# A change to a kernel

A Trainium2 kernel in raw Bass. Each change is traced through the code before it is run; then its result is given, and at the end why.

## The inputs

The reference program's inputs, by name, type and shape:

~~~text
dense_ctx: float32 [512, 16]
ids: int32 [512, 64]
tbl_0: float32 [1000, 16]
tbl_1: float32 [1250, 16]
tbl_2: float32 [125000, 16]
tbl_3: float32 [1000, 16]
tbl_4: float32 [12500, 16]
tbl_5: float32 [125000, 16]
tbl_6: float32 [1250, 16]
tbl_7: float32 [125000, 16]
tbl_8: float32 [125000, 16]
tbl_9: float32 [125000, 16]
tbl_10: float32 [12500, 16]
tbl_11: float32 [1000, 16]
tbl_12: float32 [125000, 16]
tbl_13: float32 [125000, 16]
tbl_14: float32 [125000, 16]
tbl_15: float32 [1000, 16]
tbl_16: float32 [12500, 16]
tbl_17: float32 [125000, 16]
tbl_18: float32 [1250, 16]
tbl_19: float32 [1250, 16]
tbl_20: float32 [1250, 16]
tbl_21: float32 [125000, 16]
tbl_22: float32 [1000, 16]
tbl_23: float32 [125000, 16]
tbl_24: float32 [125000, 16]
tbl_25: float32 [1250, 16]
tbl_26: float32 [125000, 16]
tbl_27: float32 [1250, 16]
tbl_28: float32 [1250, 16]
tbl_29: float32 [12500, 16]
tbl_30: float32 [12500, 16]
tbl_31: float32 [12500, 16]
tbl_32: float32 [12500, 16]
tbl_33: float32 [125000, 16]
tbl_34: float32 [12500, 16]
tbl_35: float32 [12500, 16]
tbl_36: float32 [1000, 16]
tbl_37: float32 [1250, 16]
tbl_38: float32 [1000, 16]
tbl_39: float32 [12500, 16]
tbl_40: float32 [1000, 16]
tbl_41: float32 [1250, 16]
tbl_42: float32 [1250, 16]
tbl_43: float32 [1000, 16]
tbl_44: float32 [1250, 16]
tbl_45: float32 [1250, 16]
tbl_46: float32 [12500, 16]
tbl_47: float32 [12500, 16]
tbl_48: float32 [1250, 16]
tbl_49: float32 [1000, 16]
tbl_50: float32 [1000, 16]
tbl_51: float32 [12500, 16]
tbl_52: float32 [12500, 16]
tbl_53: float32 [1000, 16]
tbl_54: float32 [1000, 16]
tbl_55: float32 [1000, 16]
tbl_56: float32 [1000, 16]
tbl_57: float32 [1250, 16]
tbl_58: float32 [1000, 16]
tbl_59: float32 [1000, 16]
tbl_60: float32 [1250, 16]
tbl_61: float32 [1250, 16]
tbl_62: float32 [1250, 16]
tbl_63: float32 [1250, 16]
W_top1: float32 [400, 512]
b_top1: float32 [512]
W_top2: float32 [512, 256]
b_top2: float32 [256]
W_top3: float32 [256, 1]
L0_rec_W0: float32 [128, 4096]
L0_rec_b0: float32 [128]
L0_rec_W1: float32 [128, 8192]
L0_rec_b1: float32 [128]
L0_rec_W2: float32 [128, 8192]
L0_rec_b2: float32 [128]
~~~

## The kernel

This version passes the check below. Parts that the changes do not touch are left out, as marked.

~~~python
from contextlib import ExitStack
import numpy as np
import concourse.bass as bass
from concourse import mybir
F32 = mybir.dt.float32
F32R = mybir.dt.float32r
I32 = mybir.dt.int32
ALU = mybir.AluOpType
ACT = mybir.ActivationFunctionType
AX = mybir.AxisListType
P = 128
BATCH, FIELDS, EMBED, HID, DENSE = 512, 64, 16, 128, 16
COLS = 512
CHUNK_B = COLS // EMBED
CHUNKS = BATCH // CHUNK_B
HALF_B = CHUNK_B // 2
SHIFTS = 8
PAIR_SHIFTS = 4
QUAD = 4
GROUP_B = P // EMBED
BLOCKS = CHUNK_B // GROUP_B
X0_ROWS = 3 * FIELDS
X1_ROWS = HID + SHIFTS
L2_GROUPS = SHIFTS * SHIFTS // QUAD // QUAD
GROUPS = 1 + L2_GROUPS
ALL_GROUPS = CHUNKS * GROUPS
SPLIT_UNITS = 3
L1_SPLIT = SPLIT_UNITS * QUAD
L2_SPLIT = L2_GROUPS * SPLIT_UNITS * QUAD
SPLIT_TILES = L1_SPLIT + L2_SPLIT
L1_PLAIN, L2_PLAIN = QUAD, L2_GROUPS * QUAD
Z_SLOT = {0: 0, 1: 1, 3: 2}
SPLIT_SLOT = {1: 0, 3: 1, 2: 2}
L1_PAIR = {1: 0, 0: 1, 2: 2, 3: 3}
COPIES = PAIR_SHIFTS + SHIFTS
LAND_SLOTS = 3
LANDED = 2 * 16
W2_PART = 16
F_BLOCK = 8
HALF_BLOCKS = FIELDS // F_BLOCK
GRAM_BLOCKS = 2 * HALF_BLOCKS
PLAIN_BLOCKS = W2_PART // F_BLOCK
TOP1, TOP2 = 512, 256
def is_plain(k):
    return k % HALF_BLOCKS < PLAIN_BLOCKS
def splits_before(k):
    return sum(not is_plain(n) for n in range(k))
class Chunk:
    def __init__(self, n, r):
        self.n, self.r = n, r
        self.par = r % 2
    def plus(self, k):
        return Chunk(self.n, self.r + k)
    def is_(self, number):
        return isinstance(self.n, int) and 2 * self.n + self.r == number
    def count(self, per_chunk, more=0):
        if isinstance(self.n, int):
            return per_chunk * (2 * self.n + self.r) + more
        return self.n * (2 * per_chunk) + (per_chunk * self.r + more)
    def turn(self, per_turn, more=0):
        if isinstance(self.n, int):
            return per_turn * (self.n + self.r // 2) + more
        return self.n * per_turn + (per_turn * (self.r // 2) + more)
class Group:
    def __init__(self, chunk, j, k=None):
        self.chunk, self.j, self.k = chunk, j, k
        self.is_first = chunk.is_(0) and j == -1
    def count(self, per_group, more=0):
        return self.chunk.count(GROUPS * per_group, per_group * (1 + self.j) + more)
    def copies(self, more=0):
        return self.chunk.count(COPIES, PAIR_SHIFTS + self.k + more)
    def land_slot(self, n):
        return (PAIR_SHIFTS + self.k + n) % LAND_SLOTS
    def landed(self, n):
        return self.chunk.count(LANDED * COPIES // LAND_SLOTS, LANDED * ((PAIR_SHIFTS + self.k + n) // LAND_SLOTS + 1))
def layer1_group(c):
    if c.is_(0):
        return Group(c, -1, -PAIR_SHIFTS)
    if c.is_(1):
        return Group(c.plus(-1), 0, 0)
    return Group(c.plus(-1), 2, 4)
def layer2_group(c, i):
    if c.is_(0):
        return Group(c, i + 1, PAIR_SHIFTS + 2 * i)
    if i < 2 or c.is_(CHUNKS - 1):
        return Group(c, i, 2 * i)
    return Group(c, i + 1, PAIR_SHIFTS + 2 * i)
def build(nc, ids, field_info, tables, dense, w0a, w0b, w0a_split, w0b_split, w1, w1_split, w2, bias, wt1, wt1d, bt1, wt2, bt2, wt3, ident, mask, out):
    x0_scratch = nc.dram_tensor("x0_scratch", (CHUNKS, X0_ROWS, COLS), F32, kind="Internal").ap()
    x1_scratch = nc.dram_tensor("x1_scratch", (CHUNKS, X1_ROWS, COLS), F32, kind="Internal").ap()
    gram_scratch = nc.dram_tensor("gram_scratch", (HID, 2 * CHUNKS, FIELDS, HALF_B), F32, kind="Internal").ap()
    with ExitStack() as ctx:
        def sb(name, shape, dt=F32):
            return ctx.enter_context(nc.sbuf_tensor(name, shape, dt))
        def ps(name, shape):
            return ctx.enter_context(nc.psum_tensor(name, shape, F32))
        def sem(name):
            return ctx.enter_context(nc.semaphore(name))
        def sb_twice(name, other, shape):
            with nc.sbuf_tensor(other, shape, F32) as whole:
                pass
            return ctx.enter_context(nc.sbuf_tensor(name, shape, F32R)), whole
        rows = sb("rows", [P, CHUNKS * HALF_B], I32)
# ... lines 104 to 112 left out
        bt1_sb = sb("bt1_sb", [P, TOP1 // P])
        bt2_sb = sb("bt2_sb", [P, TOP2 // P])
        ident_sb = sb("ident_sb", [P, P])
        mask_sb = sb("mask_sb", [P, GROUP_B])
        emb = sb("emb", [P, 2, HALF_B * EMBED])
        x0_shift = sb("x0_shift", [P, 2, SHIFTS, COLS])
        land = sb("land", [P, LAND_SLOTS, COLS])
# ... lines 120 to 123 left out
        x1 = sb("x1", [P, COLS])
        x2 = sb("x2", [P, COLS])
        x2t = sb("x2t", [P, COLS])
        blocks = sb("blocks", [P, 2, GROUP_B, FIELDS])
        gram = sb("gram", [P, FIELDS, HALF_B])
        sums = sb("sums", [P, 3, BATCH])
        work = gram[:, :, :].rearrange("p f b -> p (f b)")
# ... lines 131 to 139 left out
        def gram_view(b):
            return b.rearrange("p q (h n) -> p (q h) n", h=CHUNKS // QUAD).rearrange("p c (f b) -> p c f b", f=F_BLOCK)
        gram_buffers = [gram_view(b) for b in (z[:, 0], z[:, 1], z[:, 2], x0_shift[:, 1, 0:QUAD], x0_shift[:, 1, QUAD:])]
        GRAM_BUFFERS = len(gram_buffers)
        gram_hi, gram_lo = ([gram_view(b[:, slot]) for slot in range(len(SPLIT_SLOT))] for b in (z_hi, z_lo))
        GRAM_SLOTS = len(gram_hi)
# ... lines 146 to 150 left out
        z_ps = ps("z_ps", [P, 2, COLS])
        turn_gram_ps = ps("turn_gram_ps", [P, COLS])
        x0t_ps = ps("x0t_ps", [P, 2 * BLOCKS, FIELDS])
        ids_in, const_in, w0_in, w1_in, w1_split_in, top_in = (sem(s) for s in ("ids_in", "const_in", "w0_in", "w1_in", "w1_split_in", "top_in"))
        wt2_in = sem("wt2_in")
        w2_in = [sem(f"w2_in_{k}") for k in range(FIELDS // W2_PART)]
        w2_rounded, w2_split = sem("w2_rounded"), sem("w2_split")
# ... lines 158 to 166 left out
        x1_stored, gram_stored = sem("x1_stored"), sem("gram_stored")
# ... lines 168 to 177 left out
        x2_turned, x0_turned, gram_done = (sem(s) for s in ("x2_turned", "x0_turned", "gram_done"))
        x1_ready, x2_ready, x2t_ready, gram_staged = (sem(s) for s in ("x1_ready", "x2_ready", "x2t_ready", "gram_staged"))
        sum1_ready, sum2_ready, sum3_ready, block_ready = (sem(s) for s in ("sum1_ready", "sum2_ready", "sum3_ready", "block_ready"))
# ... lines 181 to 188 left out
            def at(*offsets):
                return [x if isinstance(x, int) else sp.compute_val(x) for x in offsets]
            def wait_all(*waits):
                for s, value in [(s, at(value)[0]) for s, value in waits]:
                    sp.wait_ge(s, value)
                sp.sem_inc(sp_passed, 1)
# ... lines 195 to 204 left out
            def store_x0(c):
                offsets = at(*(c.count(X0_ROWS * COLS, s * (COLS // 2)) for s in range(2)))
                wait_all((gathered[c.par], c.turn(16 * HALF_B, 16 * HALF_B)))
                for s in range(2):
                    src = emb[s * FIELDS:(s + 1) * FIELDS, c.par, :].rearrange("p (r n) -> p r n", r=1)
                    dst = bass.AP(x0_scratch.tensor, offsets[s],
                                  [[COLS, FIELDS], [FIELDS * COLS, 3], [1, COLS // 2]])
                    sp.dma_start(dst, src.to_broadcast([FIELDS, 3, COLS // 2])).then_inc(x0_stored[c.par], 16)
            def load_copies(c, first, end, loaded, *waits):
                offset, = at(c.count(X0_ROWS * COLS, first * SHIFTS * COLS))
                wait_all(*waits)
                sp.dma_start(x0_shift[:, c.par, first:end], bass.AP(
                    x0_scratch.tensor, offset,
                    [[COLS, P], [SHIFTS * COLS, end - first], [1, COLS]])).then_inc(loaded[c.par], 16)
            def load_x0(c):
                waits = [(x0_stored[c.par], c.turn(32, 32))]
                if not (c.is_(0) or c.is_(1)):
                    waits.append((halves_formed, Group(c.plus(-2), 4).count(2, 2)))
                load_copies(c, 1, 5, x0_loaded, *waits)
            def load_x0_rest(c):
                load_copies(c, 5, SHIFTS, x0_rest_loaded)
            def load_x0_base(c):
                if c.is_(0) or c.is_(1):
                    load_copies(c, 0, 1, x0_rest_loaded)
                else:
                    load_copies(c, 0, 1, x0_rest_loaded,
                                (x0_turned, c.count(1, -1)))
# ... lines 232 to 244 left out
            def store_x1(c):
                offsets = at(c.count(X1_ROWS * COLS), c.count(X1_ROWS * COLS, HID * COLS))
                wait_all((x1_ready, c.count(1, 1)))
                for offset, n in zip(offsets, (HID, SHIFTS)):
                    sp.dma_start(bass.AP(x1_scratch.tensor, offset, [[COLS, n], [1, COLS]]),
                                 x1[0:n, :]).then_inc(x1_stored, 16)
            def load_shift(c, i):
                g, n = layer2_group(c, i // 2), i % 2
                offset, = at(c.count(X1_ROWS * COLS, i * COLS))
                waits = [(copied, g.copies(n - LAND_SLOTS + 1))]
                if i == 0:
                    waits.append((x1_stored, c.count(32, 32)))
                wait_all(*waits)
                sp.dma_start(land[:, g.land_slot(n), :], bass.AP(
                    x1_scratch.tensor, offset, [[COLS, P], [1, COLS]])).then_inc(landed[g.land_slot(n)], LANDED)
            def store_gram(c, half):
                offset, = at(c.count(2 * FIELDS * HALF_B, half * FIELDS * HALF_B))
                wait_all((gram_staged, c.count(BLOCKS, 2 * half + 2)))
                sp.dma_start(bass.AP(gram_scratch.tensor, offset,
                                     [[2 * CHUNKS * FIELDS * HALF_B, HID], [1, FIELDS * HALF_B]]),
                             gram[:, :, :].rearrange("p f b -> p (f b)")).then_inc(gram_stored, 16)
            def round_(c, near_end=False):
                prev, nxt = c.plus(-1), c.plus(1)
                load_x0(nxt)
                load_x0_rest(nxt)
                load_pair(nxt, 0)
                load_pair(nxt, 1)
                load_x0_base(nxt)
                if not c.is_(1):
                    store_gram(c.plus(-2), 1)
                load_pair(nxt, 2)
                load_pair(nxt, 3)
                for i in range(4, SHIFTS):
                    load_shift(c, i)
                store_gram(prev, 0)
                store_x1(nxt)
                for i in range(LAND_SLOTS):
                    load_shift(nxt, i)
                load_shift(nxt, 3)
                if not near_end:
                    store_x0(c.plus(2))
# ... lines 286 to 326 left out
            def load_gram(k):
                half, fb = k // HALF_BLOCKS, k % HALF_BLOCKS
                sp.dma_start(gram_buffers[k % GRAM_BUFFERS].rearrange("p c f b -> p c (f b)"), bass.AP(
                    gram_scratch.tensor, (half * CHUNKS * FIELDS + fb * F_BLOCK) * HALF_B,
                    [[2 * CHUNKS * FIELDS * HALF_B, HID], [FIELDS * HALF_B, CHUNKS], [1, F_BLOCK * HALF_B]],
                )).then_inc(gram_loaded[k % GRAM_BUFFERS], 16)
            def reload_gram(k):
                old = k - GRAM_BUFFERS
                if is_plain(old):
                    sp.wait_ge(gram_used, old + 1)
                else:
                    sp.wait_ge(gram_split, splits_before(old) + 1)
                load_gram(k)
            def load_w2(part, groups_used):
                sp.wait_ge(used, Group(end, groups_used).count(4))
                sp.dma_start(w2_parts[part], w2[:, part * W2_PART:(part + 1) * W2_PART, :]).then_inc(w2_in[part], 16)
# ... lines 343 to 375 left out
            def begin_gathers(c):
                pool.wait_ge(rows_copied, c.count(1, 1))
                pool.sem_inc(gather_begun, 1)
            def gather(c, js):
                for j in js:
                    pool.indirect_dma_start(
                        out=emb[:, c.par, j * EMBED:(j + 1) * EMBED], out_offset=None, in_=tables,
                        in_offset=bass.IndirectOffsetOnAxis(ap=rows_chunk[:, c.par, j:j + 1], axis=0),
                    ).then_inc(gathered[c.par], 16)
            def low_part(g, pos):
                slot = SPLIT_SLOT[pos]
                pool.wait_ge(rounded, g.count(2, (pos + 1) // 2))
                pool.tensor_tensor(z_lo[:, slot], z[:, Z_SLOT[pos]], z_hi[:, slot].bitcast(F32),
                                   ALU.subtract).then_inc(subtracted, 1)
            def round_(c, look_up=True, groups=GROUPS):
                done = 0
                for j in range(groups):
                    for pos in (1, 3):
                        low_part(Group(c, j), pos)
                        if look_up and done == 0:
                            begin_gathers(c.plus(2))
                        if look_up:
                            upto = -(-HALF_B * (2 * j + pos // 2 + 1) // (2 * groups))
                            gather(c.plus(2), range(done, upto))
                            done = upto
# ... lines 401 to 410 left out
        def _(dve):
            dve.wait_ge(ids_in, 32)
            for part, cols in enumerate((slice(0, 2 * HALF_B), slice(2 * HALF_B, CHUNKS * HALF_B))):
# ... lines 414 to 419 left out
                dve.wait_ge(rows_step, step + 3)
                dve.tensor_scalar(rows[:, cols], ids_tmp[:, cols], info_sb[:, 2:3], None, ALU.add).then_inc(rows_ready, 1)
            dve.wait_ge(w0_in, 64)
            w0_flat = w0_sb[:, :, :].rearrange("p t o -> p (t o)")
            dve.tensor_tensor(w_whole[:, 0:L1_SPLIT, :], w_whole[:, 0:L1_SPLIT, :], w0b_split_stage, ALU.add).then_inc(w0_summed, 1)
            dve.tensor_tensor(w0_flat, w0_flat, w0b_stage, ALU.add).then_inc(w0_summed, 1)
            def split_weights(step, tiles):
                dve.wait_ge(w_rounded, step)
                dve.tensor_tensor(w_lo[:, tiles, :], w_whole[:, tiles, :], w_hi[:, tiles, :].bitcast(F32),
                                  ALU.subtract).then_inc(w_split, 1)
            split_weights(1, slice(0, L1_SPLIT))
            split_weights(2, slice(L1_SPLIT, SPLIT_TILES))
            dve.wait_ge(const_in, 48)
            dve.tensor_scalar(bias3_sb[:, :], bias_sb[:, 2:3], float(EMBED), None, ALU.mult).then_inc(bias3_ready, 1)
            dve.wait_ge(w0_summed, 2)
            def times(bank, tiles, x0_tiles):
                return operand[bank][:, :].rearrange("p (q n) -> p q n", q=1).to_broadcast([P, tiles, COLS]), x0_tiles
            def form(g, pos, bank, x0_tiles):
                if not g.is_first:
                    if pos == 0:
                        dve.wait_ge(used, g.count(4, -3))
                    else:
                        dve.wait_ge(subtracted, g.count(2, -2 + (pos + 1) // 2))
                dve.tensor_tensor(z[:, Z_SLOT[pos]], *times(bank, QUAD, x0_tiles), ALU.mult).then_inc(formed, 1)
            def form_half(g, half, bank, x0_tiles):
                if not g.is_first or half:
                    dve.wait_ge(halves_split, g.count(2, half))
                dve.tensor_tensor(z_ps[:, :, :], *times(bank, 2, x0_tiles), ALU.mult).then_inc(halves_formed, 1)
            def split_half(g, half):
                dve.wait_ge(halves_rounded, g.count(2, half + 1))
                tiles = slice(2 * half, 2 * half + 2)
                dve.tensor_tensor(z_lo[:, SPLIT_SLOT[2], tiles], z_ps[:, :, :],
                                  z_hi[:, SPLIT_SLOT[2], tiles].bitcast(F32), ALU.subtract).then_inc(halves_split, 1)
            def layer1(c, pos, half=None):
                g, pair = layer1_group(c), L1_PAIR[pos]
                if half != 1:
                    dve.wait_ge(copied, g.copies(pair + 1))
                if pair == 0:
                    dve.wait_ge(x0_loaded[c.par], c.turn(16, 16))
                if half is None:
                    form(g, pos, pair % 2, x0_shift[:, c.par, 1:5])
                else:
                    form_half(g, half, pair % 2, x0_shift[:, c.par, 1 + 2 * half:3 + 2 * half])
            def layer2(c, i, pos, half=None):
                g = layer2_group(c, i)
                if pos in (1, 2) and half != 1:
                    dve.wait_ge(copied, g.copies(pos // 2 + 1))
                if i == 0 and pos == 1:
                    dve.wait_ge(x0_rest_loaded[c.par], c.turn(32, 32))
                tile = QUAD * (pos % 2)
                if half is None:
                    form(g, pos, pos // 2, x0_shift[:, c.par, tile:tile + QUAD])
                else:
                    form_half(g, half, pos // 2, x0_shift[:, c.par, tile + 2 * half:tile + 2 * half + 2])
            def form_block(c, b):
                if b == 0:
                    dve.wait_ge(x0_turned, c.count(1, 1))
                if not (c.is_(0) and b < 2):
                    dve.wait_ge(gram_done, c.count(BLOCKS, b - 1))
                dve.tensor_tensor(
                    blocks[:, b % 2], x0t_ps[:, b:b + 1, :].to_broadcast([P, GROUP_B, FIELDS]),
                    mask_sb[:, :].rearrange("p (b f) -> p b f", f=1).to_broadcast([P, GROUP_B, FIELDS]),
                    ALU.mult).then_inc(block_ready, 1)
            def sum1(c):
                dve.wait_ge(x1_ready, c.count(1, 1))
                dve.tensor_reduce(sums[:, 0, bass.ds(c.count(CHUNK_B), CHUNK_B)],
                                  x1[:, :].rearrange("p (b d) -> p b d", d=EMBED), AX.X, ALU.add).then_inc(sum1_ready, 1)
            def sum2(c):
                dve.wait_ge(x2_ready, c.count(1, 1))
                dve.tensor_reduce(sums[:, 1, bass.ds(c.count(CHUNK_B), CHUNK_B)],
                                  x2[:, :].rearrange("p (b d) -> p b d", d=EMBED), AX.X, ALU.add).then_inc(sum2_ready, 1)
            def layer2_middle(c, i):
                layer2(c, i, 2, half=0)
                layer2(c, i, 3)
                split_half(layer2_group(c, i), 0)
                layer2(c, i, 2, half=1)
            def layer1_middle(c):
                layer1(c, 2, half=0)
                layer1(c, 3)
                split_half(layer1_group(c), 0)
                layer1(c, 2, half=1)
            def round_(c):
                prev, nxt = c.plus(-1), c.plus(1)
                layer2_middle(c, 0)
                layer2(c, 1, 1)
                split_half(layer2_group(c, 0), 1)
                sum1(c)
                layer2(c, 1, 0)
                layer2_middle(c, 1)
                form_block(prev, 0)
                layer1(nxt, 1)
                split_half(layer2_group(c, 1), 1)
                sum2(prev)
                layer1(nxt, 0)
                form_block(prev, 1)
                layer1_middle(nxt)
                form_block(prev, 2)
                layer2(c, 2, 1)
                split_half(layer1_group(nxt), 1)
                layer2(c, 2, 0)
                layer2_middle(c, 2)
                layer2(c, 3, 1)
                split_half(layer2_group(c, 2), 1)
                layer2(c, 3, 0)
                layer2_middle(c, 3)
                form_block(prev, 3)
                layer2(nxt, 0, 1)
                split_half(layer2_group(c, 3), 1)
                layer2(nxt, 0, 0)
# ... lines 529 to 560 left out
            sum1(end)
            layer2(end, 1, 0)
            layer2_middle(end, 1)
            form_block(prev, 0)
            layer2(end, 2, 1)
            split_half(layer2_group(end, 1), 1)
            sum2(prev)
            layer2(end, 2, 0)
            form_block(prev, 1)
            layer2_middle(end, 2)
            form_block(prev, 2)
            layer2(end, 3, 1)
            split_half(layer2_group(end, 2), 1)
            layer2(end, 3, 0)
            form_block(prev, 3)
            layer2_middle(end, 3)
            split_half(layer2_group(end, 3), 1)
            form_block(end, 0)
            form_block(end, 1)
            sum2(end)
            def split_w2(part):
                tiles = slice((part - 1) * W2_PART, part * W2_PART)
                dve.wait_ge(w2_rounded, part)
                dve.tensor_tensor(w_lo[:, tiles, :], w_whole[:, tiles, :], w_hi[:, tiles, :].bitcast(F32),
                                  ALU.subtract).then_inc(w2_split, 1)
            split_w2(1)
            form_block(end, 2)
            split_w2(2)
            form_block(end, 3)
            split_w2(3)
            for k in range(GRAM_BLOCKS):
                if not is_plain(k):
# ... lines 593 to 597 left out
        def _(act):
            def to_bank(g, n, bank, released=None):
                slot = g.land_slot(n)
                act.wait_ge(landed[slot], g.landed(n))
                if released is not None:
                    act.wait_ge(*released)
                act.activation(operand[bank][:, :], land[:, slot, :], ACT.Copy).then_inc(copied, 1)
            def released_by_layer2(g, bank):
                return (formed, g.count(3, 2)) if bank == 0 else (halves_formed, g.count(2, 2))
            def released_by_layer1(g, bank):
                return (halves_formed, g.count(2, 2)) if bank == 0 else (formed, g.count(3, 3))
            def take_rows(c):
                if c.is_(0) or c.is_(2):
                    act.wait_ge(rows_ready, 1 if c.is_(0) else 2)
                if not (c.is_(0) or c.is_(1)):
                    act.wait_ge(x0_stored[c.par], c.turn(32))
                    act.sem_inc(rows_free, 1)
                act.activation(rows_chunk[:, c.par, :], rows[:, bass.ds(c.count(HALF_B), HALF_B)], ACT.Copy).then_inc(rows_copied, 1)
            def round_unit(g, pos):
                act.wait_ge(formed, g.count(3, pos))
                if not g.is_first:
                    act.wait_ge(used, g.count(4, pos - 3))
                act.activation(z_hi[:, SPLIT_SLOT[pos]], z[:, Z_SLOT[pos]], ACT.Copy).then_inc(rounded, 1)
            def round_half(g, half):
                act.wait_ge(halves_formed, g.count(2, half + 1))
                if not g.is_first:
                    if half == 0:
                        act.wait_ge(half_used, g.count(1))
                    else:
                        act.wait_ge(used, g.count(4, -1))
                act.activation(z_hi[:, SPLIT_SLOT[2], 2 * half:2 * half + 2], z_ps[:, :, :], ACT.Copy).then_inc(halves_rounded, 1)
            def square(c):
                if not c.is_(0):
                    act.wait_ge(used, layer1_group(c.plus(-1)).count(4, 1))
                act.activation(z_sq[:, :], land[0:FIELDS, layer1_group(c).land_slot(0), :], ACT.Square).then_inc(squared, 1)
            def take_x1(c):
                act.wait_ge(used, layer1_group(c).count(4, 4))
                if not c.is_(0):
                    act.wait_ge(x1_stored, c.count(32))
                    act.wait_ge(sum1_ready, c.count(1))
                act.activation(x1[:, :], acc1[:, :], ACT.Identity, bias=bias_sb[:, 0:1]).then_inc(x1_ready, 1)
            def take_x2(c):
                act.wait_ge(used, layer2_group(c, 3).count(4, 4))
                if not c.is_(0):
                    act.wait_ge(sum2_ready, c.count(1))
                    act.wait_ge(x2_turned, c.count(1))
                act.activation(x2[:, :], acc2[:, :], ACT.Identity, bias=bias_sb[:, 1:2]).then_inc(x2_ready, 1)
            def take_x2t(c):
                act.wait_ge(x2_turned, c.count(1, 1))
                if not c.is_(0):
                    act.wait_ge(gram_done, c.count(BLOCKS))
                act.activation(x2t[:, :], turn_gram_ps[:, :], ACT.Copy).then_inc(x2t_ready, 1)
            def take_gram(c, b):
                act.wait_ge(gram_done, c.count(BLOCKS, b + 1))
                if b % 2 == 0 and not (c.is_(0) and b == 0):
                    act.wait_ge(gram_stored, c.count(32, 16 * (b // 2)))
                act.activation(gram[:, :, b % 2 * GROUP_B:(b % 2 + 1) * GROUP_B].rearrange("p f b -> p b f"),
                               turn_gram_ps[:, :].rearrange("p (b f) -> p b f", f=FIELDS), ACT.Copy).then_inc(gram_staged, 1)
            def round_(c, look_up=True):
                prev, nxt = c.plus(-1), c.plus(1)
                a, b, m, d, e, f = (layer2_group(c, 0), layer2_group(c, 1), layer1_group(nxt),
                                    layer2_group(c, 2), layer2_group(c, 3), layer2_group(nxt, 0))
                to_bank(b, 0, 0, released_by_layer2(a, 0))
                if look_up:
                    take_rows(c.plus(2))
                round_half(a, 0)
                take_x2(prev)
                round_unit(a, 3)
                if not c.is_(1):
                    take_gram(c.plus(-2), 3)
                round_half(a, 1)
                to_bank(b, 1, 1, released_by_layer2(a, 1))
                round_unit(b, 1)
                to_bank(m, 0, 0, released_by_layer2(b, 0))
                round_half(b, 0)
                take_x2t(prev)
                round_unit(b, 3)
                square(nxt)
                round_half(b, 1)
                to_bank(m, 1, 1, released_by_layer2(b, 1))
                to_bank(m, 2, 0, (formed, m.count(3, 1)))
                round_unit(m, 1)
                to_bank(m, 3, 1, (formed, m.count(3, 2)))
                round_half(m, 0)
                take_gram(prev, 0)
                round_unit(m, 3)
                to_bank(d, 0, 0, released_by_layer1(m, 0))
                round_half(m, 1)
                to_bank(d, 1, 1, released_by_layer1(m, 1))
                round_unit(d, 1)
                to_bank(e, 0, 0, released_by_layer2(d, 0))
                round_half(d, 0)
                round_unit(d, 3)
                take_x1(nxt)
                take_gram(prev, 1)
                round_half(d, 1)
                to_bank(e, 1, 1, released_by_layer2(d, 1))
                round_unit(e, 1)
                round_half(e, 0)
                to_bank(f, 0, 0, released_by_layer2(e, 0))
                round_unit(e, 3)
                take_gram(prev, 2)
                round_half(e, 1)
                to_bank(f, 1, 1, released_by_layer2(e, 1))
                round_unit(f, 1)
# ... lines 703 to 706 left out
            act.wait_ge(w0_summed, 1)
            act.activation(w_hi[:, 0:L1_SPLIT, :], w_whole[:, 0:L1_SPLIT, :], ACT.Copy).then_inc(w_rounded, 1)
            act.wait_ge(w1_split_in, 16)
            act.activation(w_hi[:, L1_SPLIT:, :], w_whole[:, L1_SPLIT:, :], ACT.Copy).then_inc(w_rounded, 1)
            to_bank(g0, 0, 0)
            to_bank(g0, 1, 1)
# ... lines 713 to 753 left out
            for i in range(L2_GROUPS):
# ... lines 755 to 761 left out
                if i == 1:
                    take_x2t(prev)
                if i == 2:
                    take_gram(prev, 0)
                round_unit(g, 3)
                if i == 0:
                    take_gram(end.plus(-2), 3)
                if i == 3:
                    take_gram(prev, 1)
                round_half(g, 1)
                if after:
                    to_bank(after, 1, 1, released_by_layer2(g, 1))
                    round_unit(after, 1)
            take_gram(prev, 2)
            take_x2(end)
            take_gram(prev, 3)
            def round_w2(part):
                tiles = slice((part - 1) * W2_PART, part * W2_PART)
                act.wait_ge(w2_in[part], 16)
                act.activation(w_hi[:, tiles, :], w_whole[:, tiles, :], ACT.Copy).then_inc(w2_rounded, 1)
            def round_gram(k):
                if is_plain(k):
                    return
                n = splits_before(k)
                act.wait_ge(gram_loaded[k % GRAM_BUFFERS], 16 * (k // GRAM_BUFFERS + 1))
                if n >= GRAM_SLOTS:
                    act.wait_ge(gram_used, 1 + [j for j in range(k) if not is_plain(j)][n - GRAM_SLOTS])
                act.activation(gram_hi[n % GRAM_SLOTS], gram_buffers[k % GRAM_BUFFERS], ACT.Copy).then_inc(gram_rounded, 1)
            round_w2(1)
            take_x2t(end)
            take_gram(end, 0)
            round_w2(2)
            take_gram(end, 1)
            round_w2(3)
            round_gram(2)
            take_gram(end, 2)
            round_gram(3)
            take_gram(end, 3)
            for k in range(4, GRAM_BLOCKS):
                round_gram(k)
            act.wait_ge(gram_used, GRAM_BLOCKS)
# ... lines 803 to 805 left out
            for m, bank in enumerate((acc1[:, :], operand[0][:, :], operand[1][:, :], z_ps[:, 0, :])):
                act.wait_ge(top1_done, m + 1)
                act.activation(h1[:, m, :], bank, ACT.Relu, bias=bt1_sb[:, m:m + 1]).then_inc(h1_ready, 1)
            for m, bank in enumerate((turn_gram_ps[:, :], x0t_ps[:, :, :].rearrange("p b f -> p (b f)"))):
                act.wait_ge(top2_done, m + 1)
                act.activation(h2[:, m, :], bank, ACT.Relu, bias=bt2_sb[:, m:m + 1]).then_inc(h2_ready, 1)
            act.wait_ge(top3_done, 1)
            act.activation(y_sb, acc2[0:1, :], ACT.Copy).then_inc(y_ready, 1)
        @block.tensor
        def _(pe):
            def float_unit(g, acc, weights, tile0, start=False):
                pe.wait_ge(formed, g.count(3, 2))
                for q in range(QUAD):
                    mm = pe.matmul(acc[:, :], weights[:, tile0 + q, :], z[:, Z_SLOT[0], q, :], start=start and q == 0, stop=False)
                mm.then_inc(used, 1)
            def split_tile(acc, tile, slot, q, stop):
                for n, (w, zz) in enumerate(((w_hi, z_hi), (w_hi, z_lo), (w_lo, z_hi))):
                    mm = pe.matmul(acc[:, :], w[:, tile, :], zz[:, slot, q, :], start=False, stop=stop and n == 2)
                return mm
            def split_unit(g, pos, acc, tile0, stop=False):
                pe.wait_ge(subtracted, g.count(2, (pos + 1) // 2))
                for q in range(QUAD):
                    mm = split_tile(acc, tile0 + q, SPLIT_SLOT[pos], q, stop and q == QUAD - 1)
                mm.then_inc(used, 1)
            def halves_unit(g, acc, tile0):
                for half, done in enumerate((half_used, used)):
                    pe.wait_ge(halves_split, g.count(2, half + 1))
                    for q in (2 * half, 2 * half + 1):
                        mm = split_tile(acc, tile0 + q, SPLIT_SLOT[2], q, False)
                    mm.then_inc(done, 1)
            def layer1(c):
                g = layer1_group(c)
                pe.wait_ge(squared, c.count(1, 1))
                if not c.is_(0):
                    pe.wait_ge(x1_ready, c.count(1))
                pe.matmul(acc1[:, :], w0_sb[0:FIELDS, L1_PLAIN, :], z_sq[:, :], start=True, stop=False)
                float_unit(g, acc1, w0_sb, 0)
                split_unit(g, 1, acc1, 0)
                halves_unit(g, acc1, QUAD)
                split_unit(g, 3, acc1, 2 * QUAD, stop=True)
            def layer2(c, i, positions):
                g = layer2_group(c, i)
                for pos in positions:
                    tile0 = L1_SPLIT + (SPLIT_UNITS * i + pos - 1) * QUAD
                    if pos == 0:
                        if i == 0 and not c.is_(0):
                            pe.wait_ge(x2_ready, c.count(1))
                        float_unit(g, acc2, w1_sb, QUAD * i, start=i == 0)
                    elif pos == 2:
                        halves_unit(g, acc2, tile0)
                    else:
                        if i == L2_GROUPS - 1 and pos == 3 and not c.is_(0):
                            pe.wait_ge(block_ready, c.count(BLOCKS))
                        split_unit(g, pos, acc2, tile0, stop=i == L2_GROUPS - 1 and pos == 3)
            def turn_x0(c):
                for b in range(BLOCKS):
                    t = pe.transpose(x0t_ps[:, b, :], x0_shift[0:FIELDS, c.par, 0, b * P:(b + 1) * P],
                                     ident_sb[0:FIELDS, 0:FIELDS])
                t.then_inc(x0_turned, 1)
            def turn_x2(c):
                if not c.is_(0):
                    pe.wait_ge(gram_staged, c.count(BLOCKS))
                pe.wait_ge(x2_ready, c.count(1, 1))
                for b in range(BLOCKS):
                    t = pe.transpose(turn_gram_ps[:, b * P:(b + 1) * P], x2[:, b * P:(b + 1) * P], ident_sb[:, :])
                t.then_inc(x2_turned, 1)
            def gram_of(c, b):
                if b == 0:
                    pe.wait_ge(x2t_ready, c.count(1, 1))
                else:
                    pe.wait_ge(gram_staged, c.count(BLOCKS, b))
                pe.wait_ge(block_ready, c.count(BLOCKS, b + 1))
                pe.matmul(turn_gram_ps[:, :], x2t[:, b * P:(b + 1) * P],
                          blocks[:, b % 2].rearrange("p b f -> p (b f)"), start=True, stop=True).then_inc(gram_done, 1)
            def round_(c, last=False):
                prev = c.plus(-1)
                layer2(c, 0, (0, 1))
                turn_x2(prev)
                layer2(c, 0, (2, 3))
                layer2(c, 1, (0,))
                gram_of(prev, 0)
                layer2(c, 1, (1, 2, 3))
                if not last:
                    layer1(c.plus(1))
                layer2(c, 2, (0,))
                gram_of(prev, 1)
                layer2(c, 2, (1, 2, 3))
                layer2(c, 3, (0,))
                gram_of(prev, 2)
                layer2(c, 3, (1, 2, 3))
                turn_x0(c)
                gram_of(prev, 3)
            c0 = Chunk(0, 0)
            pe.wait_ge(w0_summed, 2)
            pe.wait_ge(w_split, 1)
# ... lines 901 to 916 left out
            def top1_begin(m):
                pe.matmul(top_banks[m], wt1d_sb[:, m * P:(m + 1) * P], dense_sb, start=True, stop=False)
                pe.matmul(top_banks[m], wt1_sb[:, 0, m * P:(m + 1) * P], sums[:, 0, :], start=False, stop=False)
# ... lines 920 to 923 left out
            def layer3(k):
                half, fb = k // HALF_BLOCKS, k % HALF_BLOCKS
                acc = z_ps[:, 1, half * half_b:(half + 1) * half_b]
                first, last = fb == 0, fb == HALF_BLOCKS - 1
                if is_plain(k):
                    pe.wait_ge(gram_loaded[k % GRAM_BUFFERS], 16 * (k // GRAM_BUFFERS + 1))
                    pe.wait_ge(w2_in[0], 16)
                    for f in range(F_BLOCK):
                        mm = pe.matmul(acc, w2_parts[0][:, fb * F_BLOCK + f, :], gram_buffers[k % GRAM_BUFFERS][:, :, f, :],
                                       start=first and f == 0, stop=False)
                else:
                    n = splits_before(k)
                    slot = n % GRAM_SLOTS
                    pe.wait_ge(gram_split, n + 1)
                    pe.wait_ge(w2_split, fb * F_BLOCK // W2_PART)
                    for f in range(F_BLOCK):
                        tile = (fb - PLAIN_BLOCKS) * F_BLOCK + f
                        for m, (w, g) in enumerate(((w_hi, gram_hi), (w_hi, gram_lo), (w_lo, gram_hi))):
                            mm = pe.matmul(acc, w[:, tile, :], g[slot][:, :, f, :], start=False,
                                           stop=last and f == F_BLOCK - 1 and m == 2)
                mm.then_inc(gram_used, 1)
            top1_begin(0)
            turn_x2(end)
            top1_begin(1)
            gram_of(end, 0)
            top1_begin(2)
            gram_of(end, 1)
            top1_begin(3)
            layer3(0)
            gram_of(end, 2)
            layer3(1)
            gram_of(end, 3)
            pe.wait_ge(sum2_ready, CHUNKS)
            for m in range(TOP1 // P):
                pe.matmul(top_banks[m], wt1_sb[:, 1, m * P:(m + 1) * P], sums[:, 1, :], start=False, stop=False)
# ... lines 959 to 961 left out
            for m in range(TOP1 // P):
                pe.matmul(top_banks[m], wt1_sb[:, 2, m * P:(m + 1) * P], sums[:, 2, :],
                          start=False, stop=True).then_inc(top1_done, 1)
            pe.wait_ge(wt2_in, 16)
            for m, bank in enumerate((turn_gram_ps[:, :], x0t_ps[:, :, :].rearrange("p b f -> p (b f)"))):
                for k in range(TOP1 // P):
                    if m == 0:
                        pe.wait_ge(h1_ready, k + 1)
                    mm = pe.matmul(bank, wt2_sb[:, k, m * P:(m + 1) * P], h1[:, k, :],
                                   start=k == 0, stop=k == TOP1 // P - 1)
                mm.then_inc(top2_done, 1)
            for k in range(TOP2 // P):
                pe.wait_ge(h2_ready, k + 1)
                mm = pe.matmul(acc2[0:1, :], wt3_sb[:, k:k + 1], h2[:, k, :], start=k == 0, stop=k == TOP2 // P - 1)
            mm.then_inc(top3_done, 1)
def shift_rows():
    p, i, k = np.meshgrid(np.arange(P), np.arange(SHIFTS), np.arange(SHIFTS), indexing="ij")
    return ((p + i) % HID) * FIELDS + (p + SHIFTS * k) % FIELDS
def pair_fields():
    p, m, k = np.meshgrid(np.arange(P), np.arange(PAIR_SHIFTS), np.arange(1, 5), indexing="ij")
    f = (p + m + PAIR_SHIFTS * (p >= FIELDS)) % FIELDS
    g = (p + SHIFTS * k) % FIELDS
    return f.reshape(P, 16), g.reshape(P, 16)
def kernel(**inputs):
# ... lines 986 to 991 left out
    info = np.tile(np.stack([sizes, sizes - 1, first_row], axis=1), (2, 1)).astype(np.float32)
# ... lines 993 to 1004 left out
    arrays = {
# ... lines 1006 to 1012 left out
        "bt1": a["b_top1"].reshape(TOP1 // P, P).T, "wt2": a["W_top2"].reshape(TOP1 // P, P, TOP2).transpose(1, 0, 2),
        "bt2": a["b_top2"].reshape(TOP2 // P, P).T, "wt3": a["W_top3"].reshape(TOP2 // P, P).T,
        "ident": np.eye(P, dtype=np.float32),
        "mask": (np.arange(P)[:, None] // EMBED == np.arange(GROUP_B)[None, :]).astype(np.float32),
    }
    arrays = {k: np.ascontiguousarray(v) for k, v in arrays.items()}
    nc = bacc.Bacc("TRN2", target_bir_lowering=False, num_devices=1)
    aps = {k: nc.dram_tensor(f"in_{k}", v.shape, mybir.dt.from_np(v.dtype), kind="ExternalInput").ap()
           for k, v in arrays.items()}
    out = nc.dram_tensor("out_y", (BATCH, 1), F32, kind="ExternalOutput").ap()
# ... lines 1023 to 1026 left out
~~~

## The check

Each version is built for the chip and then run in the instruction-level simulator with its race detector on. The run must end, and the outputs must be finite and agree with the reference within bounds. A version can fail by a data race, a semaphore race, a deadlock, NaN or inf, wrong values, a read of memory that it has not written, or a refusal by the build. The simulator fills memory that was never written with NaN and refuses most reads of bytes that still belong to an earlier tile.

## Change 1, to the kernel above

~~~diff
--- before.py
+++ after.py
@@ -19,6 +19,10 @@
 QUAD = 4
 GROUP_B = P // EMBED
 BLOCKS = CHUNK_B // GROUP_B
+HALF_ROWS = P // 2
+TILE_B = HALF_ROWS // EMBED
+HALVES, BANK_BLOCKS = 2, BLOCKS // 2
+GRAM_BANKS = 2
 X0_ROWS = 3 * FIELDS
 X1_ROWS = HID + SHIFTS
 L2_GROUPS = SHIFTS * SHIFTS // QUAD // QUAD
@@ -113,7 +117,7 @@
         bt1_sb = sb("bt1_sb", [P, TOP1 // P])
         bt2_sb = sb("bt2_sb", [P, TOP2 // P])
         ident_sb = sb("ident_sb", [P, P])
-        mask_sb = sb("mask_sb", [P, GROUP_B])
+        mask_sb = sb("mask_sb", [P, TILE_B])
         emb = sb("emb", [P, 2, HALF_B * EMBED])
         x0_shift = sb("x0_shift", [P, 2, SHIFTS, COLS])
         land = sb("land", [P, LAND_SLOTS, COLS])
@@ -124,7 +128,7 @@
         x1 = sb("x1", [P, COLS])
         x2 = sb("x2", [P, COLS])
         x2t = sb("x2t", [P, COLS])
-        blocks = sb("blocks", [P, 2, GROUP_B, FIELDS])
+        blocks = sb("blocks", [P, BLOCKS, TILE_B, FIELDS])
         gram = sb("gram", [P, FIELDS, HALF_B])
         sums = sb("sums", [P, 3, BATCH])
         work = gram[:, :, :].rearrange("p f b -> p (f b)")
@@ -151,6 +155,7 @@
         z_ps = ps("z_ps", [P, 2, COLS])
         turn_gram_ps = ps("turn_gram_ps", [P, COLS])
         x0t_ps = ps("x0t_ps", [P, 2 * BLOCKS, FIELDS])
+        gram_banks = [turn_gram_ps[:, :], x0t_ps[:, :, :].rearrange("p b f -> p (b f)")]
         ids_in, const_in, w0_in, w1_in, w1_split_in, top_in = (sem(s) for s in ("ids_in", "const_in", "w0_in", "w1_in", "w1_split_in", "top_in"))
         wt2_in = sem("wt2_in")
         w2_in = [sem(f"w2_in_{k}") for k in range(FIELDS // W2_PART)]
@@ -471,14 +476,15 @@
                     form(g, pos, pos // 2, x0_shift[:, c.par, tile:tile + QUAD])
                 else:
                     form_half(g, half, pos // 2, x0_shift[:, c.par, tile + 2 * half:tile + 2 * half + 2])
-            def form_block(c, b):
-                if b == 0:
-                    dve.wait_ge(x0_turned, c.count(1, 1))
-                if not (c.is_(0) and b < 2):
-                    dve.wait_ge(gram_done, c.count(BLOCKS, b - 1))
+            def form_blocks(c):
+                dve.wait_ge(x0_turned, c.count(1, 1))
+                if not c.is_(0):
+                    dve.wait_ge(gram_done, c.count(HALVES))
+                shape = [P, BLOCKS, TILE_B, FIELDS]
                 dve.tensor_tensor(
-                    blocks[:, b % 2], x0t_ps[:, b:b + 1, :].to_broadcast([P, GROUP_B, FIELDS]),
-                    mask_sb[:, :].rearrange("p (b f) -> p b f", f=1).to_broadcast([P, GROUP_B, FIELDS]),
+                    blocks[:, :, :, :],
+                    x0t_ps[:, 0:BLOCKS, :].rearrange("p (k o) f -> p k o f", o=1).to_broadcast(shape),
+                    mask_sb[:, :].rearrange("p (k b f) -> p k b f", k=1, f=1).to_broadcast(shape),
                     ALU.mult).then_inc(block_ready, 1)
             def sum1(c):
                 dve.wait_ge(x1_ready, c.count(1, 1))
@@ -506,14 +512,12 @@
                 sum1(c)
                 layer2(c, 1, 0)
                 layer2_middle(c, 1)
-                form_block(prev, 0)
+                form_blocks(prev)
                 layer1(nxt, 1)
                 split_half(layer2_group(c, 1), 1)
                 sum2(prev)
                 layer1(nxt, 0)
-                form_block(prev, 1)
                 layer1_middle(nxt)
-                form_block(prev, 2)
                 layer2(c, 2, 1)
                 split_half(layer1_group(nxt), 1)
                 layer2(c, 2, 0)
@@ -522,7 +526,6 @@
                 split_half(layer2_group(c, 2), 1)
                 layer2(c, 3, 0)
                 layer2_middle(c, 3)
-                form_block(prev, 3)
                 layer2(nxt, 0, 1)
                 split_half(layer2_group(c, 3), 1)
                 layer2(nxt, 0, 0)
@@ -561,22 +564,18 @@
             sum1(end)
             layer2(end, 1, 0)
             layer2_middle(end, 1)
-            form_block(prev, 0)
+            form_blocks(prev)
             layer2(end, 2, 1)
             split_half(layer2_group(end, 1), 1)
             sum2(prev)
             layer2(end, 2, 0)
-            form_block(prev, 1)
             layer2_middle(end, 2)
-            form_block(prev, 2)
             layer2(end, 3, 1)
             split_half(layer2_group(end, 2), 1)
             layer2(end, 3, 0)
-            form_block(prev, 3)
             layer2_middle(end, 3)
             split_half(layer2_group(end, 3), 1)
-            form_block(end, 0)
-            form_block(end, 1)
+            form_blocks(end)
             sum2(end)
             def split_w2(part):
                 tiles = slice((part - 1) * W2_PART, part * W2_PART)
@@ -584,9 +583,7 @@
                 dve.tensor_tensor(w_lo[:, tiles, :], w_whole[:, tiles, :], w_hi[:, tiles, :].bitcast(F32),
                                   ALU.subtract).then_inc(w2_split, 1)
             split_w2(1)
-            form_block(end, 2)
             split_w2(2)
-            form_block(end, 3)
             split_w2(3)
             for k in range(GRAM_BLOCKS):
                 if not is_plain(k):
@@ -647,12 +644,13 @@
                 if not c.is_(0):
                     act.wait_ge(gram_done, c.count(BLOCKS))
                 act.activation(x2t[:, :], turn_gram_ps[:, :], ACT.Copy).then_inc(x2t_ready, 1)
-            def take_gram(c, b):
-                act.wait_ge(gram_done, c.count(BLOCKS, b + 1))
-                if b % 2 == 0 and not (c.is_(0) and b == 0):
-                    act.wait_ge(gram_stored, c.count(32, 16 * (b // 2)))
-                act.activation(gram[:, :, b % 2 * GROUP_B:(b % 2 + 1) * GROUP_B].rearrange("p f b -> p b f"),
-                               turn_gram_ps[:, :].rearrange("p (b f) -> p b f", f=FIELDS), ACT.Copy).then_inc(gram_staged, 1)
+            def take_gram(c, half, bank):
+                act.wait_ge(gram_done, c.count(HALVES, half + 1))
+                if bank == 0 and not (c.is_(0) and half == 0):
+                    act.wait_ge(gram_stored, c.count(32, 16 * half))
+                act.activation(gram[:, :, :].rearrange("p f (k r b) -> p r k b f", k=BANK_BLOCKS, r=GRAM_BANKS)[:, bank],
+                               gram_banks[bank].rearrange("p (k b f) -> p k b f", k=BANK_BLOCKS, f=FIELDS),
+                               ACT.Copy).then_inc(gram_staged, 1)
             def round_(c, look_up=True):
                 prev, nxt = c.plus(-1), c.plus(1)
                 a, b, m, d, e, f = (layer2_group(c, 0), layer2_group(c, 1), layer1_group(nxt),
@@ -663,8 +661,6 @@
                 round_half(a, 0)
                 take_x2(prev)
                 round_unit(a, 3)
-                if not c.is_(1):
-                    take_gram(c.plus(-2), 3)
                 round_half(a, 1)
                 to_bank(b, 1, 1, released_by_layer2(a, 1))
                 round_unit(b, 1)
@@ -679,8 +675,9 @@
                 round_unit(m, 1)
                 to_bank(m, 3, 1, (formed, m.count(3, 2)))
                 round_half(m, 0)
-                take_gram(prev, 0)
+                take_gram(prev, 0, 0)
                 round_unit(m, 3)
+                take_gram(prev, 0, 1)
                 to_bank(d, 0, 0, released_by_layer1(m, 0))
                 round_half(m, 1)
                 to_bank(d, 1, 1, released_by_layer1(m, 1))
@@ -689,14 +686,14 @@
                 round_half(d, 0)
                 round_unit(d, 3)
                 take_x1(nxt)
-                take_gram(prev, 1)
+                take_gram(prev, 1, 0)
                 round_half(d, 1)
                 to_bank(e, 1, 1, released_by_layer2(d, 1))
                 round_unit(e, 1)
                 round_half(e, 0)
                 to_bank(f, 0, 0, released_by_layer2(e, 0))
                 round_unit(e, 3)
-                take_gram(prev, 2)
+                take_gram(prev, 1, 1)
                 round_half(e, 1)
                 to_bank(f, 1, 1, released_by_layer2(e, 1))
                 round_unit(f, 1)
@@ -762,19 +759,18 @@
                 if i == 1:
                     take_x2t(prev)
                 if i == 2:
-                    take_gram(prev, 0)
+                    take_gram(prev, 0, 0)
                 round_unit(g, 3)
-                if i == 0:
-                    take_gram(end.plus(-2), 3)
+                if i == 2:
+                    take_gram(prev, 0, 1)
                 if i == 3:
-                    take_gram(prev, 1)
+                    take_gram(prev, 1, 0)
                 round_half(g, 1)
                 if after:
                     to_bank(after, 1, 1, released_by_layer2(g, 1))
                     round_unit(after, 1)
-            take_gram(prev, 2)
+            take_gram(prev, 1, 1)
             take_x2(end)
-            take_gram(prev, 3)
             def round_w2(part):
                 tiles = slice((part - 1) * W2_PART, part * W2_PART)
                 act.wait_ge(w2_in[part], 16)
@@ -789,14 +785,14 @@
                 act.activation(gram_hi[n % GRAM_SLOTS], gram_buffers[k % GRAM_BUFFERS], ACT.Copy).then_inc(gram_rounded, 1)
             round_w2(1)
             take_x2t(end)
-            take_gram(end, 0)
+            take_gram(end, 0, 0)
             round_w2(2)
-            take_gram(end, 1)
+            take_gram(end, 0, 1)
             round_w2(3)
             round_gram(2)
-            take_gram(end, 2)
+            take_gram(end, 1, 0)
             round_gram(3)
-            take_gram(end, 3)
+            take_gram(end, 1, 1)
             for k in range(4, GRAM_BLOCKS):
                 round_gram(k)
             act.wait_ge(gram_used, GRAM_BLOCKS)
@@ -854,10 +850,10 @@
                     elif pos == 2:
                         halves_unit(g, acc2, tile0)
                     else:
-                        if i == L2_GROUPS - 1 and pos == 3 and not c.is_(0):
-                            pe.wait_ge(block_ready, c.count(BLOCKS))
                         split_unit(g, pos, acc2, tile0, stop=i == L2_GROUPS - 1 and pos == 3)
             def turn_x0(c):
+                if not c.is_(0):
+                    pe.wait_ge(gram_staged, c.count(BLOCKS))
                 for b in range(BLOCKS):
                     t = pe.transpose(x0t_ps[:, b, :], x0_shift[0:FIELDS, c.par, 0, b * P:(b + 1) * P],
                                      ident_sb[0:FIELDS, 0:FIELDS])
@@ -869,14 +865,20 @@
                 for b in range(BLOCKS):
                     t = pe.transpose(turn_gram_ps[:, b * P:(b + 1) * P], x2[:, b * P:(b + 1) * P], ident_sb[:, :])
                 t.then_inc(x2_turned, 1)
-            def gram_of(c, b):
-                if b == 0:
+            def gram_of(c, half):
+                if half == 0:
                     pe.wait_ge(x2t_ready, c.count(1, 1))
+                    pe.wait_ge(block_ready, c.count(1, 1))
                 else:
-                    pe.wait_ge(gram_staged, c.count(BLOCKS, b))
-                pe.wait_ge(block_ready, c.count(BLOCKS, b + 1))
-                pe.matmul(turn_gram_ps[:, :], x2t[:, b * P:(b + 1) * P],
-                          blocks[:, b % 2].rearrange("p b f -> p (b f)"), start=True, stop=True).then_inc(gram_done, 1)
+                    pe.wait_ge(gram_staged, c.count(BLOCKS, GRAM_BANKS))
+                for k in range(BANK_BLOCKS):
+                    b = half * BANK_BLOCKS + k
+                    for r in range(GRAM_BANKS):
+                        rows = slice(r * HALF_ROWS, (r + 1) * HALF_ROWS)
+                        mm = pe.matmul(gram_banks[r][:, k * TILE_B * FIELDS:(k + 1) * TILE_B * FIELDS],
+                                       x2t[rows, b * P:(b + 1) * P],
+                                       blocks[rows, b].rearrange("p b f -> p (b f)"), start=True, stop=True)
+                mm.then_inc(gram_done, 1)
             def round_(c, last=False):
                 prev = c.plus(-1)
                 layer2(c, 0, (0, 1))
@@ -890,11 +892,8 @@
                 layer2(c, 2, (0,))
                 gram_of(prev, 1)
                 layer2(c, 2, (1, 2, 3))
-                layer2(c, 3, (0,))
-                gram_of(prev, 2)
-                layer2(c, 3, (1, 2, 3))
+                layer2(c, 3, range(QUAD))
                 turn_x0(c)
-                gram_of(prev, 3)
             c0 = Chunk(0, 0)
             pe.wait_ge(w0_summed, 2)
             pe.wait_ge(w_split, 1)
@@ -947,12 +946,10 @@
             top1_begin(1)
             gram_of(end, 0)
             top1_begin(2)
-            gram_of(end, 1)
             top1_begin(3)
             layer3(0)
-            gram_of(end, 2)
+            gram_of(end, 1)
             layer3(1)
-            gram_of(end, 3)
             pe.wait_ge(sum2_ready, CHUNKS)
             for m in range(TOP1 // P):
                 pe.matmul(top_banks[m], wt1_sb[:, 1, m * P:(m + 1) * P], sums[:, 1, :], start=False, stop=False)
@@ -1013,7 +1010,7 @@
         "bt1": a["b_top1"].reshape(TOP1 // P, P).T, "wt2": a["W_top2"].reshape(TOP1 // P, P, TOP2).transpose(1, 0, 2),
         "bt2": a["b_top2"].reshape(TOP2 // P, P).T, "wt3": a["W_top3"].reshape(TOP2 // P, P).T,
         "ident": np.eye(P, dtype=np.float32),
-        "mask": (np.arange(P)[:, None] // EMBED == np.arange(GROUP_B)[None, :]).astype(np.float32),
+        "mask": (np.arange(P)[:, None] % HALF_ROWS // EMBED == np.arange(TILE_B)[None, :]).astype(np.float32),
     }
     arrays = {k: np.ascontiguousarray(v) for k, v in arrays.items()}
     nc = bacc.Bacc("TRN2", target_bir_lowering=False, num_devices=1)
~~~

### Trace

1. The diff, hunk by hunk.
 - Constants: HALF_ROWS=64, TILE_B=4, HALVES=2, BANK_BLOCKS=2, GRAM_BANKS=2. Existing: BLOCKS=4, GROUP_B=8, CHUNK_B=32, HALF_B=16, CHUNKS=16.
 - `mask_sb` becomes [P,4]; `blocks` becomes [P,4,4,64].
 - `gram_banks` names the `turn_gram_ps` and `x0t_ps` banks.
 - DVE: four `form_block` calls become one `form_blocks`, one `block_ready` per chunk; the calls move in `round_`, the last round and the tail.
 - ACT: `take_gram(c, half, bank)`, with its calls moved.
 - PE: a `block_ready` wait leaves `layer2`; `turn_x0` gains a `gram_staged` wait; `gram_of(c, half)` issues four K=64 matmuls and one `gram_done`; calls are reordered.
 - Host: the mask is taken modulo 64.

2. Shapes and space. `blocks` was 2·8·64=1024 floats per partition and is now 4·4·64=1024, so it is unchanged; the mask shrinks. `x0t_ps` is 8·64=512 floats, one 2 KiB bank, so `gram_banks[1]` is [P,512]. No space question remains.

3. Are the `form_blocks` operands legal? Output is [P,4,4,64]. The first input, `x0t_ps[:, 0:BLOCKS, :]` with `o=1`, broadcasts to the same shape with a zero step in dim 2. The mask, [P,1,4,1], broadcasts in dims 1 and 3. Each has three free dims after the partition, and `s3s3d3_tt` carries three 3-D patterns with the partition count held apart. Only one tensor input is in PSUM, which is the limit the Trainium skill's PSUM page gives. Legal.

4. Is the arithmetic right? Partition p of `x2t` in block b is batch p//16, embed p%16. Rows r·64 to r·64+63 hold batches 4r to 4r+3, and mask `p % 64 // 16 == b` selects them. Bank r, column (k,b,f), then holds batch half·16+8k+4r+b. The `take_gram` view `"p f (k r b) -> p r k b f"` with k=2, r=2 leaves b=4, so it writes index 8k+4r+b. The values agree.

5. Do two row tiles collide? r=0 uses rows 0–63 and writes only `turn_gram_ps`; r=1 uses rows 64–127 and writes only `x0t_ps`. The PSUM page says different row tiles may not be in one bank at once; here they are in different banks. `turn_x0` (rows 0–63, `x0t_ps`) is separated from the r=1 matmuls by `x0_turned`, `form_blocks`, then `block_ready`. With `start=True` on k=1, bits of the bank are cleared but not data, and k=0's columns receive nothing more, so they survive.

6. Does gram overwrite `x0t_ps` before it is consumed? `gram_of(c, 0)` waits `block_ready` at `c.count(1, 1)`, given on completion of `form_blocks(c)`, the only reader of the transposes. Next, can `turn_x0(c)` overwrite unread gram? It waits `gram_staged` at 4c, and `take_gram` runs four times per chunk (two halves, two banks), so all copies of chunk c−1 are done. This also stands in for the removed `block_ready` wait. Closed.

7. `blocks` reuse: `form_blocks(c)` waits `gram_done` at `c.count(HALVES)`=2c. With two increments per chunk, chunk 1 waits for 2, exactly chunk 0's total. Matches.

8. `gram_staged` and `gram_stored`: `gram_of(c, 1)` waits 4c+2, both copies of half 0. `store_gram` waits 4c+2 and 4c+4, unchanged and still right. `take_gram` with bank 0 waits 32c+16·half stored; bank 1 follows it on the same in-order engine. `turn_x2(c)` waits 4c. All agree.

9. `gram_done` changed its rate from 4 to 2 per chunk, so every wait on it must follow. Waits printed: `form_blocks` (2c, altered), `take_gram` (`c.count(HALVES, half + 1)`, altered), and `take_x2t`, which the diff shows only as context:
 `if not c.is_(0): act.wait_ge(gram_done, c.count(BLOCKS))`.
 This still asks for 4c. Can it be met?

10. By hand. Chunk 0: `take_x2t(0)` skips the wait; x2t_ready=1; `gram_of(0, 0)` and `gram_of(0, 1)` bring `gram_done` to 2. Chunk 1: `take_x2t(1)` asks for `gram_done` ≥ 4. The third increment comes from `gram_of(1, 0)`, which first does `pe.wait_ge(x2t_ready, c.count(1, 1))`, that is ≥ 2. The second `x2t_ready` increment is the one attached to the activation in `take_x2t(1)`, behind the wait for 4. So ACT needs 4 from PE while `gram_done` is 2, and PE needs 2 from ACT while `x2t_ready` is 1. No other printed line increments either semaphore.

11. Is the point reached? In round 1, ACT runs `take_x2t(0)`, then the four `take_gram` calls of chunk 0. `take_gram(0,1,1)` needs `gram_done` 2, given by `gram_of(0, 1)`, which PE issues before `layer2(1, 3)`; PE's `turn_x0(1)` needs `gram_staged` 4, after that copy, and ACT does not need `turn_x0(1)` for it. No block there. In round 2, `take_x2(1)` precedes `take_x2t(1)`, where ACT stops. A middle chunk such as c=7 would ask 28 against 14, and c=15 would ask 60 against 30, so no later chunk rescues it.

12. Remaining places. The tail calls `gram_of(end, 0)` and `gram_of(end, 1)` with four `take_gram` calls match in count, but are never reached. Lines of the prologue and of `load_pair` are left out and bear on neither semaphore's printed increments.

13. Weighing. The operands, bank use and staging order hold. The stale count in `take_x2t` is a circular wait between ACT and PE at chunk 1, certain on every schedule, with nothing found that fails before it. The forecast is a deadlock in the second steady round.

Verdict before the run: it deadlocks (chance of passing: 2 in 100).

### Result

The version deadlocked.

~~~text
DeadlockException: Deadlock detected!
simulate(): machine quiescent with 8 timeline(s) still parked — deadlock:
  Core 0: PE waits for ACT, ACT waits for PE.
  The program has branches, so an instruction said to be still to come may never run.
  Core 0: PE is stuck at I-3567 (EventSemaphore, just before kernel.py:878): x2t_ready (Sem151) is 1 and must be >= 2. ACT I-2252 (Activation, kernel.py:646) would add 1, but ACT is stuck at it; 4 more instructions would add to it.
  Core 0: ACT is stuck at I-2252 (Activation, kernel.py:646): gram_done (Sem148) is 2 and must be >= 4. PE I-3571 (Matmult, kernel.py:878) would add 1, but comes 4 instructions after I-3567, where PE is stuck; 9 more instructions would add to it.
  Core 0: DVE is stuck at I-1435 (TensorTensor, kernel.py:456): halves_rounded (Sem141) is 25 and must be >= 26. ACT I-2197 (Activation, kernel.py:625) adds 1 on each pass of its loop, and ACT is stuck in that loop at I-2252; 37 more instructions would add to it.
  Core 0: PL is stuck at I-933 (TensorTensor, kernel.py:393): rounded (Sem140) is 25 and must be >= 26. ACT I-2214 (Activation, kernel.py:617) adds 1 on each pass of its loop, and ACT is stuck in that loop at I-2252; 36 more instructions would add to it.
  Core 0: SP is stuck at I-335 (EventSemaphore, just before kernel.py:248): squared (Sem137) is 3 and must be >= 4. ACT I-2263 (Activation, kernel.py:629) would add 1, but comes 5 instructions after I-2252
~~~

## Trying a fix

Steps 9 and 10 found it. ACT I-2252 at `take_x2t(1)` still asks `c.count(BLOCKS)` of `gram_done` (2, needs 4), while PE I-3567 needs `x2t_ready` 2, which only that activation adds. The repair must count two increments per chunk, `c.count(HALVES)`; no other printed `gram_done` wait keeps the old rate.

~~~diff
--- before.py
+++ after.py
@@ -643,5 +643,5 @@
                 act.wait_ge(x2_turned, c.count(1, 1))
                 if not c.is_(0):
-                    act.wait_ge(gram_done, c.count(BLOCKS))
+                    act.wait_ge(gram_done, c.count(HALVES))
                 act.activation(x2t[:, :], turn_gram_ps[:, :], ACT.Copy).then_inc(x2t_ready, 1)
             def take_gram(c, half, bank):
~~~

With `c.count(HALVES)`, `take_x2t(c)` waits for exactly both halves of chunk c-1, the last readers of `x2t`, and `gram_of(c, 0)` still follows `x2t_ready`, so the cycle opens without a race. No space changes. The remaining risk is a fault this one hid: later chunks and the tail have not run, and left-out SP or PE lines may count these semaphores. The printed staging, storing and bank-reuse counts agree, so a pass is likely. Chance of passing: 88 in 100.

The patched version passed the check.

The pass confirms that the wait for two increments per chunk lets every chunk and the tail finish with agreeing values; the patched version was not run on a chip. The patch cures the fault, adds no order beyond the reads of `x2t`, and gives up nothing of the change.

## Why change 1 failed

A wait's target must be reachable from increments that do not themselves depend on that wait. The rule follows from the code: the engines' orders and counts must admit a first step. Before the change, four `gram_of` calls per chunk, each with its own increment, made `c.count(BLOCKS)` the exact end of chunk c−1's reads of `x2t`. The cycle lies in the program's own semaphores, so a chip would hang too (not run).

The trace in hindsight. The forecast before the run was right, and steps 9 and 10 decided it. Step 11's round is confirmed: `squared` stopped at 3 and `halves_rounded` at 25, which is round 2 just after the first half of its second layer-2 group. Step 13's "second steady round" leans on the left-out loop set-up. Steps 3 to 8 concern operands, banks and staging; the failing run stopped too early to settle them all.

To carry over. When a change alters how many times per chunk a semaphore is incremented, list every wait on that semaphore, including those the diff shows only as context, and recompute each target for the first chunk that does not skip it.
